# A change to a kernel

A Trainium2 kernel in Tile for eight cores. Each change is traced through the code before it is run; then its result is given, and at the end why.

## The reference

~~~python
import numpy as np
import jax
import jax.numpy as jnp
def _softmax(x, axis=-1):
    return jax.nn.softmax(x, axis=axis)
def _gelu(x):
    return jax.nn.gelu(x, approximate=True)
def _silu(x):
    return jax.nn.silu(x)
def _sigmoid(x):
    return jax.nn.sigmoid(x)
def _layernorm(x, axis=-1, eps=1e-05):
    m = jnp.mean(x, axis=axis, keepdims=True)
    v = jnp.var(x, axis=axis, keepdims=True)
    return (x - m) / jnp.sqrt(v + eps)
def _scatter_add(tgt, idx, src, axis=0):
    return tgt.at[idx].add(src)
def _segment_sum(src, seg, n):
    return jax.ops.segment_sum(src, seg, n)
kernel_name = 'mk_xattn_seq_d1_seqx_r4_17b4b7'
def setup_float32(seed: int=0):
    np.random.seed(seed)
    _w = jnp.asarray
    def _rec_inputs():
        import jax
        import jax.numpy as jnp
        _rk = jax.random.key(0)
        x = -0.000719 + 1.001 * jax.random.normal(jax.random.fold_in(_rk, 1), (8, 512, 320), jnp.float32)
        _lenS = 512 - jax.random.randint(jax.random.fold_in(_rk, 7), (8,), 0, max(1, 512 // 4) + 1, jnp.int32)
        _lenS2 = 512 - jax.random.randint(jax.random.fold_in(_rk, 8), (8,), 0, max(1, 512 // 4) + 1, jnp.int32)
        _ctx_2048P = jax.random.normal(jax.random.fold_in(_rk, 11), (8, 16, 512), jnp.float32)
        _ctx_2048c = jax.random.dirichlet(jax.random.fold_in(_rk, 511), 0.3 * jnp.ones((16,), jnp.float32), (8, 512))
        _ctx_2048t = jnp.einsum('bsk,bkd->bsd', _ctx_2048c, _ctx_2048P)
        _ctx_2048t = _ctx_2048t * jax.lax.rsqrt(jnp.mean(jnp.square(_ctx_2048t)) + 1e-12) * 0.953939
        ctx_2048 = 0.00257118 + 0.99863 * (_ctx_2048t + 0.3 * jax.random.normal(jax.random.fold_in(_rk, 611), (8, 512, 512), jnp.float32))
        fside_S_0 = jax.random.uniform(jax.random.fold_in(_rk, 12), (512,), jnp.float32, 0.0, 0.999706)
        return (x, ctx_2048, fside_S_0)
    x, ctx_2048, fside_S_0 = _rec_inputs()
    def _L0_xattn_setup():
        import jax, jax.numpy as jnp
        import numpy as np
        HEADS = 20
        NUM_TOKENS = 4
        IP_SCALE = 1.0
        SEM_SCALE = 0.5
        RESCALE = 1.0
        EPS = 1e-12
        def _l2norm(x, axis=-1):
            n = jnp.sqrt(jnp.sum(x * x, axis=axis, keepdims=True))
            return x / jnp.maximum(n, EPS)
        key = jax.random.key(0)
        ks = jax.random.split(key, 10)
        B, S, C = (2, 256, 320)
        T, E = (81, 512)
        inp = {'hidden_states': jax.random.normal(ks[0], (B, S, C), jnp.float32), 'encoder_hidden_states': jax.random.normal(ks[1], (B, T, E), jnp.float32), 'spatial_mask': jax.random.uniform(ks[2], (S,), jnp.float32), 'W_q': jax.random.normal(ks[3], (C, C), jnp.float32) * C ** (-0.5), 'W_k': jax.random.normal(ks[4], (E, C), jnp.float32) * E ** (-0.5), 'W_v': jax.random.normal(ks[5], (E, C), jnp.float32) * E ** (-0.5), 'W_k_ip': jax.random.normal(ks[6], (E, C), jnp.float32) * E ** (-0.5), 'W_v_ip': jax.random.normal(ks[7], (E, C), jnp.float32) * E ** (-0.5), 'W_out': jax.random.normal(ks[8], (C, C), jnp.float32) * C ** (-0.5), 'b_out': jnp.zeros((C,), jnp.float32)}
        return inp
    _L0_xattn_all = _L0_xattn_setup()
    _L0_xattn_in = {k: v for k, v in _L0_xattn_all.items() if k in ('W_q', 'W_k', 'W_v', 'W_k_ip', 'W_v_ip', 'W_out', 'b_out')}
    del _L0_xattn_all
    return {'x': x, 'ctx_2048': ctx_2048, 'fside_S_0': fside_S_0, 'L0_xattn_W_q': _L0_xattn_in['W_q'], 'L0_xattn_W_k': _L0_xattn_in['W_k'], 'L0_xattn_W_v': _L0_xattn_in['W_v'], 'L0_xattn_W_k_ip': _L0_xattn_in['W_k_ip'], 'L0_xattn_W_v_ip': _L0_xattn_in['W_v_ip'], 'L0_xattn_W_out': _L0_xattn_in['W_out'], 'L0_xattn_b_out': _L0_xattn_in['b_out']}
def reference_float32(x, ctx_2048, fside_S_0, L0_xattn_W_q, L0_xattn_W_k, L0_xattn_W_v, L0_xattn_W_k_ip, L0_xattn_W_v_ip, L0_xattn_W_out, L0_xattn_b_out):
    import jax
    import jax.numpy as jnp
    def _L0_xattn_ref(hidden_states, encoder_hidden_states, spatial_mask, W_q, W_k, W_v, W_k_ip, W_v_ip, W_out, b_out):
        import jax, jax.numpy as jnp
        import numpy as np
        HEADS = 20
        NUM_TOKENS = 4
        IP_SCALE = 1.0
        SEM_SCALE = 0.5
        RESCALE = 1.0
        EPS = 1e-12
        def _l2norm(x, axis=-1):
            n = jnp.sqrt(jnp.sum(x * x, axis=axis, keepdims=True))
            return x / jnp.maximum(n, EPS)
        B, S, C = hidden_states.shape
        H = HEADS
        Dh = C // H
        attn_scale = Dh ** (-0.5)
        residual = hidden_states
        text_ehs = encoder_hidden_states[:, :-NUM_TOKENS]
        ip_ehs = encoder_hidden_states[:, -NUM_TOKENS:]
        def heads(x):
            return x.reshape(B, -1, H, Dh).transpose(0, 2, 1, 3)
        q = heads(hidden_states @ W_q)
        k_t = heads(text_ehs @ W_k)
        v_t = heads(text_ehs @ W_v)
        scores_t = jnp.einsum('bhsd,bhtd->bhst', q, k_t) * attn_scale
        probs_t = jax.nn.softmax(scores_t, axis=-1)
        text_out = jnp.einsum('bhst,bhtd->bhsd', probs_t, v_t)
        text_out = text_out.transpose(0, 2, 1, 3).reshape(B, S, C)
        k_ip = heads(ip_ehs @ W_k_ip)
        v_ip = heads(ip_ehs @ W_v_ip)
        attn_scores = jnp.einsum('bhsd,bhnd->bhsn', q, k_ip) * attn_scale
        qsem = jnp.einsum('bhst,bte->bhse', probs_t, text_ehs)
        qsem = _l2norm(qsem)
        ip_n = _l2norm(ip_ehs)
        sem = jnp.einsum('bhse,bne->bhsn', qsem, ip_n)
        sem = jax.lax.stop_gradient(sem)
        fused = attn_scores + SEM_SCALE * sem
        probs_ip = jax.nn.softmax(fused, axis=-1)
        probs_ip = probs_ip * spatial_mask[None, None, :, None]
        ip_out = jnp.einsum('bhsn,bhnd->bhsd', probs_ip, v_ip)
        ip_out = ip_out.transpose(0, 2, 1, 3).reshape(B, S, C)
        out = text_out + IP_SCALE * ip_out
        out = out @ W_out + b_out
        out = out + residual
        return out / RESCALE
    x = _L0_xattn_ref(x, ctx_2048, fside_S_0, L0_xattn_W_q, L0_xattn_W_k, L0_xattn_W_v, L0_xattn_W_k_ip, L0_xattn_W_v_ip, L0_xattn_W_out, L0_xattn_b_out)
    return x
_drawn_inputs = setup_float32
def setup_float32(seed=0):
    import zlib
    import numpy as np
    out = dict(_drawn_inputs(seed))
    spreads = {'L0_xattn_b_out': (0.0, 0.1)}
    factors = {}
    for name, (base, spread) in spreads.items():
        noise = np.random.default_rng([zlib.crc32(name.encode()), seed]).standard_normal(out[name].shape)
        drawn = base * np.exp(spread * noise) if base else spread * noise
        out[name] = jnp.asarray(drawn.astype(out[name].dtype))
    for name, factor in factors.items():
        out[name] = (out[name] * factor).astype(out[name].dtype)
    return out
def setup_inputs():
    return {k: jnp.asarray(v).astype(jnp.bfloat16) for k, v in setup_float32(0).items()}
def reference(**inputs):
    out = reference_float32(**{k: v.astype(jnp.float32) for k, v in inputs.items()})
    return jax.tree.map(lambda v: v.astype(jnp.bfloat16), out)
~~~

## The kernel

This version passes the check below.

~~~python
import numpy as np
import ml_dtypes
import concourse.bass as bass
from concourse import mybir
from contextlib import ExitStack
F32 = mybir.dt.float32
BF = mybir.dt.bfloat16
I32 = mybir.dt.int32
ACT = mybir.ActivationFunctionType
ALU = mybir.AluOpType
AX = mybir.AxisListType
ENG = mybir.EngineType
HEADS = [0, 2, 4, 6, 1, 3, 5, 7, 8, 10, 12, 14, 9, 11, 13, 15, 16, 18, 17, 19]
BLK = [0, 0, 1, 1, 2]
TK = [128, 128, 128, 124]
NU = 20
GUARD_STEP = 7
BOUND2 = 120.0 ** 2
def input_shard_spec():
    return {
        "x": (("core_a", "core_b", "hbm"), None, None),
        "ctx_2048": (("core_a", "core_b", "hbm"), None, None),
    }
def _const():
    ident = np.eye(128, dtype=np.float32)
    ind = np.zeros((128, 32), np.float32)
    mq = np.zeros((128, 3, 20), np.float32)
    mv = np.zeros((128, 3, 20), np.float32)
    par = np.zeros((128, 5), np.float32)
    one = np.zeros((128, 5), np.float32)
    for p in range(128):
        ind[p, p // 32] = 1.0
        for blk in range(3):
            c = blk * 128 + (p if blk < 2 else p % 64)
            mq[p, blk, c // 16] = 1
            if blk < 2 or p < 64:
                mv[p, blk, c // 16] = 1
        g, odd = p // 32, (p // 16) % 2
        for quad in range(5):
            want = quad % 2 if quad < 4 else (0 if g < 2 else 1)
            par[p, quad] = 1.0 if odd == want else 0.0
            one[p, quad] = 1.0 if (odd != want and p % 16 == 0) else 0.0
    f = np.concatenate([mq.reshape(128, 60), mv.reshape(128, 60), par, one], 1)
    b = np.concatenate([ident, ind], 1)
    return b.astype(ml_dtypes.bfloat16), f.astype(np.float32)
def kernel(tc, ins, outs):
    nc = tc.nc
    with ExitStack() as st:
        _body(tc, nc, ins, outs[0], st)
def _body(tc, nc, ins, out, st):
    x, ctx, fs = ins["x"], ins["ctx_2048"], ins["fside_S_0"]
    Wq, Wk, Wv = ins["L0_xattn_W_q"], ins["L0_xattn_W_k"], ins["L0_xattn_W_v"]
    Wki, Wvi = ins["L0_xattn_W_k_ip"], ins["L0_xattn_W_v_ip"]
    Wo, bo = ins["L0_xattn_W_out"], ins["L0_xattn_b_out"]
    b_np, f_np = _const()
    b_d = nc.inline_tensor(b_np, name="c_ident")
    f_d = nc.inline_tensor(f_np, name="c_masks")
    PS = bass.MemoryType.PSUM
    pe, dve, act, pool = nc.tensor, nc.vector, nc.scalar, nc.gpsimd
    cst = st.enter_context(tc.tile_pool(name="cst", bufs=1))
    wk = st.enter_context(tc.tile_pool(name="wk", bufs=3))
    fw = st.enter_context(tc.tile_pool(name="fw", bufs=2))
    def ct(shape, dt, name):
        return cst.tile(shape, dt, name=name)
    ctx_sb = ct([128, 4, 512], BF, "ctx_sb")
    x_sb = ct([128, 4, 384], BF, "x_sb")
    wq_sb = ct([128, 3, 384], BF, "wq_sb")
    wk_sb = ct([128, 4, 384], BF, "wk_sb")
    wvg_sb = ct([128, 4, 324], BF, "wvg_sb")
    wki_sb = ct([128, 4, 384], BF, "wki_sb")
    wvi_sb = ct([128, 4, 384], BF, "wvi_sb")
    wf_sb = ct([128, 4, 320], BF, "wf_sb")
    fs_sb = ct([128, 4], BF, "fs_sb")
    cb = ct([128, 160], BF, "cb")
    fm = ct([128, 130], F32, "fm")
    ident, ind = cb[:, 0:128], cb[:, 128:160]
    ctxT = ct([128, 4, 512], BF, "ctxT")
    xT = ct([128, 3, 512], BF, "xT")
    qM = ct([128, 5, 512], BF, "qM")
    kM = ct([128, 5, 512], BF, "kM")
    sq = ct([128, 2, 5, 512], BF, "sq")
    M = ct([128, 4, 512], BF, "M")
    VG = ct([128, 4, 20, 32], BF, "VG")
    E21 = ct([128, 32], BF, "E21")
    ones = ct([128, 128], BF, "ones")
    warm = ct([128, 512], BF, "warm")
    kbd = ct([128, 3, 20, 4], BF, "kbd")
    vbd = ct([128, 3, 20, 4], BF, "vbd")
    ipsq = ct([128, 4, 4], BF, "ipsq")
    ipr = ct([128, 4], F32, "ipr")
    fs32 = ct([128, 4], F32, "fs32")
    gm = ct([128, 8], F32, "gm")
    okb = ct([128, 2], BF, "okb")
    cnt = ct([1, 4], F32, "cnt")
    flag = ct([1, 1], I32, "flag")
    Fs = [ct([128, 512], BF, "F%d" % i) for i in range(2)]
    def r4(w):
        return w.rearrange("(k p) c -> p k c", p=128)
    sy, sc_ = nc.sync, nc.scalar
    sc_.dma_start(cb[:], b_d[:, :])
    sy.dma_start(ctx_sb[:, 0, :], ctx[0, 0:128, :])
    sc_.dma_start(ctx_sb[:, 1, :], ctx[0, 128:256, :])
    sy.dma_start(ctx_sb[:, 2, :], ctx[0, 256:384, :])
    sc_.dma_start(ctx_sb[:, 3, :], ctx[0, 384:512, :])
    pool.dma_start(fm[:], f_d[:, :])
    sy.dma_start(wk_sb[:, :, 0:320], r4(Wk[:, :]))
    sc_.dma_start(x_sb[:, :, 0:320], r4(x[0]))
    sy.dma_start(wq_sb[:, 0:2, 0:320], r4(Wq[0:256, :]))
    sc_.dma_start(wq_sb[0:64, 2, 0:320], Wq[256:320, :])
    sy.dma_start(wvg_sb[:, :, 0:320], r4(Wv[:, :]))
    dve.memset(warm[:], 0.0)
    pool.memset(x_sb[:, :, 320:384], 0.0)
    pool.memset(wq_sb[64:128, 2, 0:320], 0.0)
    pool.memset(ones[:], 1.0)
    pool.memset(E21[:], 0.0)
    pool.memset(E21[:, 21:22], 1.0)
    pool.memset(VG[:], 0.0)
    pool.memset(VG[:, :, :, 16:17], 1.0)
    pool.memset(wf_sb[:, 2:4, :], 0.0)
    for F in Fs:
        pool.memset(F[:, 320:512], 0.0)
        pool.memset(F[:, 464:465], 1.0)
    sy.dma_start(wki_sb[:, :, 0:320], r4(Wki[:, :]))
    sy.dma_start(wvi_sb[:, :, 0:320], r4(Wvi[:, :]))
    sy.dma_start(wf_sb[:, 0:2, :], r4(Wo[0:256, :]))
    sy.dma_start(wf_sb[0:64, 2, :], Wo[256:320, :])
    sy.dma_start(wf_sb[80:81, 3, :], bo[:].rearrange("(o c) -> o c", o=1))
    sy.dma_start(fs_sb[:], fs[:].rearrange("(k p) -> p k", p=128))
    for w in (wk_sb, wq_sb, wki_sb, wvi_sb):
        pool.tensor_copy(w[:, :, 320:384], w[:, :, 256:320])
    act.preload_act_table_set("natural_log_exp_and_others")
    yp = st.enter_context(tc.tile_pool(name="yp", bufs=3, space=PS))
    op = st.enter_context(tc.tile_pool(name="op", bufs=1, space=PS))
    evs = [0]
    def evac(o, i):
        evs[0] += 1
        (dve.tensor_copy if evs[0] % 2 else act.copy)(o, i)
    def kq(blk, tk, tq):
        def lhs(w, kc):
            return w[:, kc, blk * 128:(blk + 1) * 128]
        quads = [q for q in range(5) if BLK[q] == blk]
        for kc in range(4):
            pe.matmul(tk[:], lhs(wk_sb, kc), ctxT[:, kc, :], start=kc == 0, stop=kc == 3)
        for i, q in enumerate(quads):
            p, o = fm[:, 120 + q:121 + q], fm[:, 125 + q:126 + q]
            if i == 0:
                dve.tensor_scalar(kM[:, q, :], tk[:], p, o, ALU.mult, ALU.add)
            else:
                act.activation(kM[:, q, :], tk[:], ACT.Identity, bias=o, scale=p)
        for kc in range(3):
            pe.matmul(tq[:], lhs(wq_sb, kc), xT[:, kc, :], start=kc == 0, stop=kc == 2)
        for i, q in enumerate(quads):
            p = fm[:, 120 + q:121 + q]
            if i == 0:
                dve.tensor_scalar(qM[:, q, :], tq[:], p, None, ALU.mult)
            else:
                act.mul(qM[:, q, :], tq[:], p)
        for q in quads:
            pool.tensor_tensor(sq[:, 0, q, :], kM[:, q, :], kM[:, q, :], ALU.mult)
            pool.tensor_tensor(sq[:, 1, q, :], qM[:, q, :], qM[:, q, :], ALU.mult)
    def ytile(shape, dt=F32):
        return yp.tile(shape, dt, name="y", tag="y")
    def gram(j):
        n = 128 * (j + 1)
        t = ytile([128, 512])
        for ec in range(4):
            pe.matmul(t[:, :n], ctxT[:, ec, j * 128:(j + 1) * 128], ctxT[:, ec, 0:n], start=ec == 0, stop=ec == 3)
        dve.tensor_copy(M[:, j, n - 128:n], t[:, n - 128:n])
        if j:
            act.mul(M[:, j, 0:n - 128], t[:, 0:n - 128], 2.0)
    def ipnorm():
        pool.tensor_tensor(ipsq[:], ctxT[:, :, 508:512], ctxT[:, :, 508:512], ALU.mult)
        pool.tensor_copy(wvg_sb[:, :, 320:324], ctxT[:, :, 508:512])
        t = ytile([128, 4])
        for ec in range(4):
            pe.matmul(t[:], ones[:], ipsq[:, ec, :], start=ec == 0, stop=ec == 3)
        dve.tensor_scalar(ipr[:], t[:], 1e-24, float(2.0 ** 20), ALU.max, ALU.mult)
        act.activation(ipr[:], ipr[:], ACT.Ln)
        act.activation(ipr[:], ipr[:], ACT.Exp, scale=-0.5)
        dve.tensor_scalar(ipr[:], ipr[:], 1024.0, None, ALU.mult)
    def vg(tb):
        t = ytile([128, 324])
        for ec in range(4):
            pe.matmul(t[:], ctxT[:, ec, tb * 128:(tb + 1) * 128], wvg_sb[:, ec, :], start=ec == 0, stop=ec == 3)
        act.copy(VG[:, tb, :, 0:16], t[:, 0:320].rearrange("p (h d) -> p h d", h=20))
        dve.tensor_tensor(VG[:, tb, :, 17:21], t[:, 320:324].unsqueeze(1).broadcast_to([128, 20, 4]),
                          ipr[:].unsqueeze(1).broadcast_to([128, 20, 4]), ALU.mult)
    def ipw():
        dve.tensor_copy(fs32[:], fs_sb[:])
        for (w, bd, off) in ((wki_sb, kbd, 0), (wvi_sb, vbd, 60)):
            t = ytile([128, 3, 4])
            for blk in range(3):
                for ec in range(4):
                    pe.matmul(t[:, blk, :], w[:, ec, blk * 128:blk * 128 + 128], ctxT[:, ec, 508:512], start=ec == 0, stop=ec == 3)
            for blk in range(3):
                dve.tensor_tensor(
                    bd[:, blk, :, :],
                    fm[:, off + blk * 20:off + blk * 20 + 20].unsqueeze(2).broadcast_to([128, 20, 4]),
                    t[:, blk, :].unsqueeze(1).broadcast_to([128, 20, 4]), ALU.mult)
        t = ytile([128, 320])
        for kc in range(3):
            pe.matmul(t[0:80, :], vbd[:, kc, :, :].rearrange("p u n -> p (u n)"), wf_sb[:, kc, :], start=kc == 0, stop=kc == 2)
        act.copy(wf_sb[0:80, 3, :], t[0:80, :])
    P, Z, R, O = {}, {}, {}, {}
    def scores(u, pt=None):
        sb, quad = divmod(u, 5)
        S = sp.tile([128, 4, 512], F32, name="S", tag="S")
        for tb in range(4):
            for g in range(4):
                pe.matmul(S[:, g, tb * 128:(tb + 1) * 128],
                          kM[32 * g:32 * g + 32, quad, tb * 128:(tb + 1) * 128],
                          qM[32 * g:32 * g + 32, quad, sb * 128:(sb + 1) * 128],
                          start=True, stop=True, tile_position=(32 * g, 0))
        if pt is None:
            pt = wk.tile([128, 4, 4, 128], BF, name="P", tag="P")
        P[u] = pt
        for hf in range(2):
            act.activation(pt[:, 2 * hf:2 * hf + 2, :, :].rearrange("p g t s -> p g (t s)"),
                           S[:, 2 * hf:2 * hf + 2, :], ACT.Exp, scale=0.25)
    def Y(u, i):
        y = ytile([128, 512])
        m = TK[i]
        for j in range(i, 4):
            k = TK[j]
            pe.matmul(y[:m, :].rearrange("p (g s) -> p g s", g=4), M[:k, j, i * 128:i * 128 + m], P[u][:k, :, j, :],
                      start=j == i, stop=j == 3)
        dve.tensor_tensor(Z[u][:m, i, :].rearrange("p (g s) -> p g s", g=4),
                          y[:m, :].rearrange("p (g s) -> p g s", g=4), P[u][:m, :, i, :], ALU.mult)
    def ztile(u):
        Z[u] = wk.tile([128, 4, 512], BF, name="Z", tag="Z")
    def outp(u):
        sb, quad = divmod(u, 5)
        o = op.tile([128, 128], F32, name="O", tag="O")
        for j in range(4):
            k = TK[j]
            for g in range(4):
                pe.matmul(o[32 * g:32 * g + 32, :], VG[:k, j, HEADS[quad * 4 + g], :], P[u][:k, g, j, :],
                          start=j == 0, stop=False, tile_position=(0, 32 * g))
        for j in range(4):
            k = TK[j]
            for g in range(4):
                pe.matmul(o[32 * g:32 * g + 32, :], E21[:k, :], Z[u][:k, j, g * 128:(g + 1) * 128],
                          start=False, stop=j == 3, tile_position=(0, 32 * g))
        if sb not in R:
            R[sb] = fw.tile([128, 5, 128], BF, name="R", tag="R")
        act.copy(R[sb][:, quad, :], o[:])
    fin = {}
    def fin0(sb):
        d = fin[sb] = {}
        t = ytile([128, 20, 32], BF)
        for quad in range(5):
            if quad < 4:
                b, a = divmod(quad, 2)
                dst = t[:, b * 8:b * 8 + 8, :].rearrange("p (g a) r -> p a g r", a=2)[:, a]
            else:
                dst = t[:, 16:20, :].rearrange("p (g a) r -> p a g r", a=2)
            pe.transpose(dst, R[sb][:, quad, :], ident)
        T = d["T"] = fw.tile([128, 20, 32], BF, name="Tt", tag="Tt")
        act.copy(T[:], t[:])
        i = ytile([128, 80])
        for quad in range(5):
            pe.matmul(i[:], qM[:, quad, sb * 128:(sb + 1) * 128], kbd[:, BLK[quad], :, :].rearrange("p u n -> p (u n)"),
                      start=quad == 0, stop=quad == 4)
        ips = d["ips"] = fw.tile([128, 80], F32, name="ips", tag="ips")
        act.copy(ips[:], i[:])
    def fin1(sb):
        d = fin[sb]
        T, F = d["T"], Fs[sb % 2]
        sc = d["sc"] = fw.tile([128, 8, 20], F32, name="sc", tag="sc")
        rden, n2, L, r, w = [sc[:, i, :] for i in range(5)]
        dve.reciprocal(rden, T[:, :, 16])
        dve.tensor_tensor(n2, T[:, :, 21], rden, ALU.mult)
        dve.tensor_tensor(n2, n2, rden, ALU.mult)
        dve.tensor_scalar(n2, n2, 1e-24, float(2.0 ** 20), ALU.max, ALU.mult)
        act.activation(L, n2, ACT.Ln)
        act.activation(r, L, ACT.Exp, scale=-0.5)
        dve.tensor_tensor(F[:, 0:320].rearrange("p (u d) -> p u d", u=20), T[:, :, 0:16],
                          rden.unsqueeze(2).broadcast_to([128, 20, 16]), ALU.mult)
    def fin2(sb):
        d = fin[sb]
        T, ips, sc = d["T"], d["ips"], d["sc"]
        big = d["big"] = fw.tile([128, 3, 20, 4], F32, name="big", tag="big")
        rden, n2, L, r, w, mx, sm, rs = [sc[:, i, :] for i in range(8)]
        sem, f1, ee = big[:, 0], big[:, 1], big[:, 2]
        fl = "p u n -> p (u n)"
        dve.tensor_tensor(w, r, rden, ALU.mult)
        dve.tensor_tensor(sem, T[:, :, 17:21], w.unsqueeze(2).broadcast_to([128, 20, 4]), ALU.mult)
        dve.tensor_scalar(sem, sem, float(2.0 ** -10), float(-2.0 ** -10), ALU.min, ALU.max)
        dve.scalar_tensor_tensor(f1.rearrange(fl), sem.rearrange(fl), 2048.0, ips[:], ALU.mult, ALU.add)
        dve.tensor_reduce(mx, f1, AX.X, ALU.max)
        dve.tensor_tensor(f1, f1, mx.unsqueeze(2).broadcast_to([128, 20, 4]), ALU.subtract)
        act.activation(ee, f1, ACT.Exp, scale=0.25)
    def fin3(sb):
        d = fin[sb]
        sc, ee, F = d["sc"], d["big"][:, 2], Fs[sb % 2]
        sm, rs = sc[:, 6, :], sc[:, 7, :]
        dve.tensor_reduce(sm, ee, AX.X, ALU.add)
        dve.reciprocal(rs, sm)
        dve.tensor_scalar(rs, rs, fs32[:, sb:sb + 1], None, ALU.mult)
        dve.tensor_tensor(F[:, 384:464].rearrange("p (u n) -> p u n", u=20), ee,
                          rs.unsqueeze(2).broadcast_to([128, 20, 4]), ALU.mult)
    def fin4(sb):
        d = fin[sb]
        F = Fs[sb % 2]
        t = ytile([128, 4, 128], BF)
        for i in range(4):
            pe.transpose(t[:, i, :], F[:, i * 128:(i + 1) * 128], ident)
        FT = d["FT"] = fw.tile([128, 4, 128], BF, name="FT", tag="FT")
        act.copy(FT[:], t[:])
    def fin5(sb):
        FT = fin[sb]["FT"]
        o = ytile([128, 320])
        for i in range(4):
            pe.matmul(o[:], FT[:, i, :], wf_sb[:, i, :], start=i == 0, stop=i == 3)
        mine = fw.tile([128, 320], BF, name="mine", tag="mine")
        dve.tensor_tensor(mine[:], o[:], x_sb[:, sb, 0:320], ALU.add)
        ev = fw.tile([128, 8, 320], BF, name="ev", tag="ev")
        with tc.collective(replica_groups=[list(range(8))], shared_outs=[ev[:]], sems=1) as cc:
            (recv,) = cc.sems
            inc = cc.remote_dma_broadcast_einops(ev[:], mine[:], remote_sem=recv, repeat="R p f -> S p R f")
            cc.wait_inc(recv, inc, acquire=[ev[:]])
        nc.sync.dma_start(out[:, sb * 128:(sb + 1) * 128, :].rearrange("r p c -> p r c"), ev[:])
    def guard_norms():
        for z in range(2):
            for part in range(2):
                t = ytile([128, 512])
                for g in range(4):
                    pe.matmul(t[32 * g:32 * g + 32, :], ind, sq[:, z, g if part == 0 else 4, :], start=True, stop=True,
                              tile_position=(0, 32 * g))
                dve.tensor_reduce(gm[:, part * 2 + z:part * 2 + z + 1], t[:], AX.X, ALU.max)
    def guard_ok():
        for part in range(2):
            dve.tensor_tensor(gm[:, 4 + part:5 + part], gm[:, 2 * part:2 * part + 1], gm[:, 2 * part + 1:2 * part + 2], ALU.mult)
        dve.tensor_scalar(okb[:], gm[:, 4:6], BOUND2, None, ALU.is_le)
    def guard_flag():
        t = ytile([32, 2])
        pe.matmul(t[:], ones[:, 0:32], okb[:], start=True, stop=True, tile_position=(0, 0))
        dve.tensor_reduce(cnt[:, 0:1], t[0:1, :], AX.X, ALU.add)
        dve.tensor_scalar(flag[:], cnt[:, 0:1], 255.5, None, ALU.is_lt)
    def fallback():
        mx = ct([128, 4], F32, "mx")
        W = ct([128, 128], BF, "Wm")
        for quad in range(5):
            for sb in range(4):
                S = sp.tile([128, 4, 512], F32, name="S", tag="S")
                for g in range(4):
                    pe.matmul(S[:, g, 0:508], qM[32 * g:32 * g + 32, quad, sb * 128:(sb + 1) * 128],
                              kM[32 * g:32 * g + 32, quad, 0:508], start=True, stop=True, tile_position=(32 * g, 0))
                dve.tensor_reduce(mx[:], S[:, :, 0:508], AX.X, ALU.max)
                dve.memset(W[:], 0.0)
                for g in range(4):
                    want = quad % 2 if quad < 4 else (0 if g < 2 else 1)
                    r = 32 * g + 16 * (1 - want)
                    dve.tensor_scalar(W[:, r:r + 1], mx[:, g:g + 1], -1.0, None, ALU.mult)
                t = ytile([128, 128], BF)
                pe.transpose(t[:], W[:], ident)
                v = qM[:, quad, sb * 128:(sb + 1) * 128]
                dve.tensor_tensor(v, v, t[:], ALU.add)
        g = GUARD_STEP
        for u in range(g + 2):
            scores(u, P[u] if u >= g else None)
            if u <= g:
                if u < g:
                    ztile(u)
                for i in range(4):
                    Y(u, i)
            if u < g:
                outp(u)
    steps = {u: [[], []] for u in range(NU + 1)}
    steps[1][0] = [lambda: kq(2, ytile([128, 512]), ytile([128, 512]))]
    steps[1][1] = [ipw]
    steps[4][1] = [guard_norms]
    steps[5][0] = [guard_ok]
    steps[5][1] = [guard_flag]
    for sb in range(3):
        b = GUARD_STEP + 1 if sb == 0 else 5 * sb + 6
        steps[b][0].append(lambda sb=sb: fin0(sb))
        steps[b + 1][0].append(lambda sb=sb: fin1(sb))
        steps[b + 2][0].append(lambda sb=sb: fin2(sb))
        steps[b + 3][0].append(lambda sb=sb: (fin3(sb), fin4(sb)))
        steps[b + 3][1].append(lambda sb=sb: fin5(sb))
    def man():
        return tc.manual_schedule(engines={ENG.PE, ENG.Activation, ENG.DVE})
    def step(u):
        if u + 1 < NU:
            scores(u + 1)
        ztile(u)
        Y(u, 0)
        for f in steps[u][0]:
            f()
        Y(u, 1)
        Y(u, 2)
        Y(u, 3)
        if u in (4, 5):
            outp(u - 1)
            for f in steps[u][1]:
                f()
        else:
            for f in steps[u][1]:
                f()
            outp(u - 1)
    with man():
        with tc.tile_pool(name="pp", bufs=4, space=PS) as pp:
            def ptile(shape, dt):
                return pp.tile(shape, dt, name="pt", tag="pt")
            t = ptile([128, 512], F32)
            for _ in range(8):
                pe.matmul(t[:], warm[:, 0:128], warm[:], start=True, stop=True)
            for tb in range(4):
                t = ptile([128, 4, 128], BF)
                for ec in range(4):
                    pe.transpose(t[:, ec, :], ctx_sb[:, tb, ec * 128:(ec + 1) * 128], ident)
                evac(ctxT[:, :, tb * 128:(tb + 1) * 128], t[:])
            for sb in range(4):
                t = ptile([128, 3, 128], BF)
                for kc in range(3):
                    pe.transpose(t[:, kc, :], x_sb[:, sb, kc * 128:(kc + 1) * 128], ident)
                evac(xT[:, :, sb * 128:(sb + 1) * 128], t[:])
            kq(0, ptile([128, 512], F32), ptile([128, 512], F32))
        sp = st.enter_context(tc.tile_pool(name="sp", bufs=1, space=PS, reuse_waits="tile"))
        gram(3)
        scores(0)
        gram(2)
        gram(1)
        gram(0)
        ipnorm()
        scores(1)
        ztile(0)
        Y(0, 3)
        Y(0, 2)
        kq(1, ytile([128, 512]), ytile([128, 512]))
        Y(0, 1)
        Y(0, 0)
        for tb in range(4):
            vg(tb)
        for u in range(1, GUARD_STEP + 1):
            step(u)
    fv = nc.values_load(flag[0:1, 0:1], engines=[ENG.PE, ENG.Activation, ENG.DVE, ENG.Pool])
    with tc.If(fv != 0):
        fallback()
    with man():
        for u in range(GUARD_STEP + 1, NU):
            step(u)
        outp(NU - 1)
        fin0(3)
        fin1(3)
        fin2(3)
        fin3(3)
        fin4(3)
        fin5(3)
~~~

## The check

Each version is built for the chip and then run in the instruction-level simulator with its race detector on. The run must end, and the outputs must be finite and agree with the reference within bounds. A version can fail by a data race, a semaphore race, a deadlock, NaN or inf, wrong values, a read of memory that it has not written, or a refusal by the build. The simulator fills memory that was never written with NaN and refuses most reads of bytes that still belong to an earlier tile. Tile gives a tile its slot at its first write; tiles of one tag take their slots in the order in which the code first writes them, while other ready work may be reordered; a deadlock over slots is found when the kernel is built. The race detector takes semaphore waits and drains, with what follows from them, as order. Queue order serves between TensorE's matmuls and transposes, except in the row-tile case below; on another engine it does not order a compute instruction's write after an earlier compute instruction's read, whatever the distance. It also counts as data races, when nothing orders them, two engines on one PSUM bank and 32-partition quadrant, reads included; two matmuls from different row tiles of one tiling mode into one bank and quadrant; and two Pool instructions in which different Q7 cores both read or both write the same 16 partitions, the cores being counted from each operand's start partition. A wait on an engine's compute instruction covers its earlier compute instructions. Most reads of SBUF or PSUM bytes last written under another tensor's name are refused, padding included.

## Change 1, to the kernel above

~~~diff
--- before.py
+++ after.py
@@ -14,7 +14,7 @@
 BLK = [0, 0, 1, 1, 2]
 TK = [128, 128, 128, 124]
 NU = 20
-GUARD_STEP = 7
+GUARD_STEP = 5
 BOUND2 = 120.0 ** 2
 def input_shard_spec():
     return {
@@ -76,9 +76,11 @@
     ident, ind = cb[:, 0:128], cb[:, 128:160]
     ctxT = ct([128, 4, 512], BF, "ctxT")
     xT = ct([128, 3, 512], BF, "xT")
-    qM = ct([128, 5, 512], BF, "qM")
+    qM = ct([128, 4, 5, 128], BF, "qM")
     kM = ct([128, 5, 512], BF, "kM")
     sq = ct([128, 2, 5, 512], BF, "sq")
+    R = ct([128, 20, 128], BF, "R")
+    W = ct([128, 5, 128], BF, "W")
     M = ct([128, 4, 512], BF, "M")
     VG = ct([128, 4, 20, 32], BF, "VG")
     E21 = ct([128, 32], BF, "E21")
@@ -117,6 +119,7 @@
     pool.memset(VG[:], 0.0)
     pool.memset(VG[:, :, :, 16:17], 1.0)
     pool.memset(wf_sb[:, 2:4, :], 0.0)
+    pool.memset(W[:], 0.0)
     for F in Fs:
         pool.memset(F[:, 320:512], 0.0)
         pool.memset(F[:, 464:465], 1.0)
@@ -152,12 +155,12 @@
         for i, q in enumerate(quads):
             p = fm[:, 120 + q:121 + q]
             if i == 0:
-                dve.tensor_scalar(qM[:, q, :], tq[:], p, None, ALU.mult)
+                dve.tensor_scalar(qM[:, :, q, :], tq[:].rearrange("p (b s) -> p b s", b=4), p, None, ALU.mult)
             else:
-                act.mul(qM[:, q, :], tq[:], p)
+                act.mul(qM[:, :, q, :], tq[:].rearrange("p (b s) -> p b s", b=4), p)
         for q in quads:
             pool.tensor_tensor(sq[:, 0, q, :], kM[:, q, :], kM[:, q, :], ALU.mult)
-            pool.tensor_tensor(sq[:, 1, q, :], qM[:, q, :], qM[:, q, :], ALU.mult)
+            act.activation(sq[:, 1, q, :].rearrange("p (b s) -> p b s", b=4), qM[:, :, q, :], ACT.Square)
     def ytile(shape, dt=F32):
         return yp.tile(shape, dt, name="y", tag="y")
     def gram(j):
@@ -182,7 +185,10 @@
         t = ytile([128, 324])
         for ec in range(4):
             pe.matmul(t[:], ctxT[:, ec, tb * 128:(tb + 1) * 128], wvg_sb[:, ec, :], start=ec == 0, stop=ec == 3)
-        act.copy(VG[:, tb, :, 0:16], t[:, 0:320].rearrange("p (h d) -> p h d", h=20))
+        act.copy(VG[:, tb, 0:16, 0:16].rearrange("p (b a g) d -> p b a g d", b=2, a=2),
+                 t[:, 0:256].rearrange("p (b g a d) -> p b a g d", b=2, g=4, a=2))
+        act.copy(VG[:, tb, 16:20, 0:16].rearrange("p (a g) d -> p a g d", a=2),
+                 t[:, 256:320].rearrange("p (g a d) -> p a g d", g=2, a=2))
         dve.tensor_tensor(VG[:, tb, :, 17:21], t[:, 320:324].unsqueeze(1).broadcast_to([128, 20, 4]),
                           ipr[:].unsqueeze(1).broadcast_to([128, 20, 4]), ALU.mult)
     def ipw():
@@ -201,49 +207,50 @@
         for kc in range(3):
             pe.matmul(t[0:80, :], vbd[:, kc, :, :].rearrange("p u n -> p (u n)"), wf_sb[:, kc, :], start=kc == 0, stop=kc == 2)
         act.copy(wf_sb[0:80, 3, :], t[0:80, :])
-    P, Z, R, O = {}, {}, {}, {}
-    def scores(u, pt=None):
-        sb, quad = divmod(u, 5)
+    P, Z = {}, {}
+    def scores_at(kq_, qq_, pt):
         S = sp.tile([128, 4, 512], F32, name="S", tag="S")
         for tb in range(4):
             for g in range(4):
-                pe.matmul(S[:, g, tb * 128:(tb + 1) * 128],
-                          kM[32 * g:32 * g + 32, quad, tb * 128:(tb + 1) * 128],
-                          qM[32 * g:32 * g + 32, quad, sb * 128:(sb + 1) * 128],
+                pe.matmul(S[:, g, tb * 128:(tb + 1) * 128], kq_(32 * g, tb), qq_(32 * g),
                           start=True, stop=True, tile_position=(32 * g, 0))
-        if pt is None:
-            pt = wk.tile([128, 4, 4, 128], BF, name="P", tag="P")
-        P[u] = pt
         for hf in range(2):
             act.activation(pt[:, 2 * hf:2 * hf + 2, :, :].rearrange("p g t s -> p g (t s)"),
                            S[:, 2 * hf:2 * hf + 2, :], ACT.Exp, scale=0.25)
-    def Y(u, i):
+    def scores(u):
+        sb, quad = divmod(u, 5)
+        if u not in P:
+            P[u] = wk.tile([128, 4, 4, 128], BF, name="P", tag="P")
+        scores_at(lambda r, tb: kM[r:r + 32, quad, tb * 128:(tb + 1) * 128], lambda r: qM[r:r + 32, sb, quad, :], P[u])
+    def Y_at(p, z, i):
         y = ytile([128, 512])
         m = TK[i]
         for j in range(i, 4):
             k = TK[j]
-            pe.matmul(y[:m, :].rearrange("p (g s) -> p g s", g=4), M[:k, j, i * 128:i * 128 + m], P[u][:k, :, j, :],
+            pe.matmul(y[:m, :].rearrange("p (g s) -> p g s", g=4), M[:k, j, i * 128:i * 128 + m], p[:k, :, j, :],
                       start=j == i, stop=j == 3)
-        dve.tensor_tensor(Z[u][:m, i, :].rearrange("p (g s) -> p g s", g=4),
-                          y[:m, :].rearrange("p (g s) -> p g s", g=4), P[u][:m, :, i, :], ALU.mult)
-    def ztile(u):
-        Z[u] = wk.tile([128, 4, 512], BF, name="Z", tag="Z")
-    def outp(u):
-        sb, quad = divmod(u, 5)
+        dve.tensor_tensor(z[:m, i, :].rearrange("p (g s) -> p g s", g=4),
+                          y[:m, :].rearrange("p (g s) -> p g s", g=4), p[:m, :, i, :], ALU.mult)
+    def Y(u, i):
+        if u not in Z:
+            Z[u] = wk.tile([128, 4, 512], BF, name="Z", tag="Z")
+        Y_at(P[u], Z[u], i)
+    def outp_at(p, z, v, r):
         o = op.tile([128, 128], F32, name="O", tag="O")
         for j in range(4):
             k = TK[j]
             for g in range(4):
-                pe.matmul(o[32 * g:32 * g + 32, :], VG[:k, j, HEADS[quad * 4 + g], :], P[u][:k, g, j, :],
+                pe.matmul(o[32 * g:32 * g + 32, :], v(k, j, g), p[:k, g, j, :],
                           start=j == 0, stop=False, tile_position=(0, 32 * g))
         for j in range(4):
             k = TK[j]
             for g in range(4):
-                pe.matmul(o[32 * g:32 * g + 32, :], E21[:k, :], Z[u][:k, j, g * 128:(g + 1) * 128],
+                pe.matmul(o[32 * g:32 * g + 32, :], E21[:k, :], z[:k, j, g * 128:(g + 1) * 128],
                           start=False, stop=j == 3, tile_position=(0, 32 * g))
-        if sb not in R:
-            R[sb] = fw.tile([128, 5, 128], BF, name="R", tag="R")
-        act.copy(R[sb][:, quad, :], o[:])
+        act.copy(r, o[:])
+    def outp(u):
+        sb, quad = divmod(u, 5)
+        outp_at(P[u], Z[u], lambda k, j, g: VG[:k, j, quad * 4 + g, :], R[:, u, :])
     fin = {}
     def fin0(sb):
         d = fin[sb] = {}
@@ -254,50 +261,54 @@
                 dst = t[:, b * 8:b * 8 + 8, :].rearrange("p (g a) r -> p a g r", a=2)[:, a]
             else:
                 dst = t[:, 16:20, :].rearrange("p (g a) r -> p a g r", a=2)
-            pe.transpose(dst, R[sb][:, quad, :], ident)
+            pe.transpose(dst, R[:, sb * 5 + quad, :], ident)
         T = d["T"] = fw.tile([128, 20, 32], BF, name="Tt", tag="Tt")
         act.copy(T[:], t[:])
         i = ytile([128, 80])
         for quad in range(5):
-            pe.matmul(i[:], qM[:, quad, sb * 128:(sb + 1) * 128], kbd[:, BLK[quad], :, :].rearrange("p u n -> p (u n)"),
+            pe.matmul(i[:], qM[:, sb, quad, :], kbd[:, BLK[quad], :, :].rearrange("p u n -> p (u n)"),
                       start=quad == 0, stop=quad == 4)
         ips = d["ips"] = fw.tile([128, 80], F32, name="ips", tag="ips")
         act.copy(ips[:], i[:])
     def fin1(sb):
         d = fin[sb]
+        e = dve if sb == 3 else pool
         T, F = d["T"], Fs[sb % 2]
         sc = d["sc"] = fw.tile([128, 8, 20], F32, name="sc", tag="sc")
         rden, n2, L, r, w = [sc[:, i, :] for i in range(5)]
         dve.reciprocal(rden, T[:, :, 16])
-        dve.tensor_tensor(n2, T[:, :, 21], rden, ALU.mult)
-        dve.tensor_tensor(n2, n2, rden, ALU.mult)
-        dve.tensor_scalar(n2, n2, 1e-24, float(2.0 ** 20), ALU.max, ALU.mult)
+        e.tensor_tensor(n2, T[:, :, 21], rden, ALU.mult)
+        e.tensor_tensor(n2, n2, rden, ALU.mult)
+        e.tensor_scalar(n2, n2, 1e-24, float(2.0 ** 20), ALU.max, ALU.mult)
         act.activation(L, n2, ACT.Ln)
         act.activation(r, L, ACT.Exp, scale=-0.5)
-        dve.tensor_tensor(F[:, 0:320].rearrange("p (u d) -> p u d", u=20), T[:, :, 0:16],
+        e.tensor_tensor(F[:, 0:320].rearrange("p (u d) -> p u d", u=20), T[:, :, 0:16],
                           rden.unsqueeze(2).broadcast_to([128, 20, 16]), ALU.mult)
     def fin2(sb):
         d = fin[sb]
+        e = dve if sb == 3 else pool
         T, ips, sc = d["T"], d["ips"], d["sc"]
         big = d["big"] = fw.tile([128, 3, 20, 4], F32, name="big", tag="big")
         rden, n2, L, r, w, mx, sm, rs = [sc[:, i, :] for i in range(8)]
         sem, f1, ee = big[:, 0], big[:, 1], big[:, 2]
         fl = "p u n -> p (u n)"
-        dve.tensor_tensor(w, r, rden, ALU.mult)
-        dve.tensor_tensor(sem, T[:, :, 17:21], w.unsqueeze(2).broadcast_to([128, 20, 4]), ALU.mult)
-        dve.tensor_scalar(sem, sem, float(2.0 ** -10), float(-2.0 ** -10), ALU.min, ALU.max)
-        dve.scalar_tensor_tensor(f1.rearrange(fl), sem.rearrange(fl), 2048.0, ips[:], ALU.mult, ALU.add)
+        e.tensor_scalar(w, r, 2048.0, None, ALU.mult)
+        e.tensor_tensor(w, w, rden, ALU.mult)
+        e.tensor_tensor(sem, T[:, :, 17:21], w.unsqueeze(2).broadcast_to([128, 20, 4]), ALU.mult)
+        e.tensor_scalar(sem, sem, 2.0, -2.0, ALU.min, ALU.max)
+        e.tensor_tensor(f1.rearrange(fl), sem.rearrange(fl), ips[:], ALU.add)
         dve.tensor_reduce(mx, f1, AX.X, ALU.max)
-        dve.tensor_tensor(f1, f1, mx.unsqueeze(2).broadcast_to([128, 20, 4]), ALU.subtract)
+        e.tensor_tensor(f1, f1, mx.unsqueeze(2).broadcast_to([128, 20, 4]), ALU.subtract)
         act.activation(ee, f1, ACT.Exp, scale=0.25)
     def fin3(sb):
         d = fin[sb]
+        e = dve if sb == 3 else pool
         sc, ee, F = d["sc"], d["big"][:, 2], Fs[sb % 2]
         sm, rs = sc[:, 6, :], sc[:, 7, :]
         dve.tensor_reduce(sm, ee, AX.X, ALU.add)
         dve.reciprocal(rs, sm)
-        dve.tensor_scalar(rs, rs, fs32[:, sb:sb + 1], None, ALU.mult)
-        dve.tensor_tensor(F[:, 384:464].rearrange("p (u n) -> p u n", u=20), ee,
+        e.tensor_scalar(rs, rs, fs32[:, sb:sb + 1], None, ALU.mult)
+        e.tensor_tensor(F[:, 384:464].rearrange("p (u n) -> p u n", u=20), ee,
                           rs.unsqueeze(2).broadcast_to([128, 20, 4]), ALU.mult)
     def fin4(sb):
         d = fin[sb]
@@ -320,8 +331,8 @@
             inc = cc.remote_dma_broadcast_einops(ev[:], mine[:], remote_sem=recv, repeat="R p f -> S p R f")
             cc.wait_inc(recv, inc, acquire=[ev[:]])
         nc.sync.dma_start(out[:, sb * 128:(sb + 1) * 128, :].rearrange("r p c -> p r c"), ev[:])
-    def guard_norms():
-        for z in range(2):
+    def guard_norms(z):
+        if True:
             for part in range(2):
                 t = ytile([128, 512])
                 for g in range(4):
@@ -339,66 +350,72 @@
         dve.tensor_scalar(flag[:], cnt[:, 0:1], 255.5, None, ALU.is_lt)
     def fallback():
         mx = ct([128, 4], F32, "mx")
-        W = ct([128, 128], BF, "Wm")
-        for quad in range(5):
-            for sb in range(4):
+        pt = ct([128, 4, 4, 128], BF, "ptmp")
+        zt = ct([128, 4, 512], BF, "ztmp")
+        q5 = ct([128, 5, 128], BF, "q5")
+        k1 = ct([128, 512], BF, "k1")
+        q1 = ct([128, 128], BF, "q1")
+        v1 = ct([128, 4, 4, 32], BF, "v1")
+        r1 = ct([128, 128], BF, "r1")
+        with tc.For_i(0, 4, 1) as sb:
+            cur = qM[:, bass.ds(sb, 1), :, :].rearrange("p o q s -> p (o q) s")
+            dve.tensor_copy(q5[:], cur)
+            for quad in range(5):
                 S = sp.tile([128, 4, 512], F32, name="S", tag="S")
                 for g in range(4):
-                    pe.matmul(S[:, g, 0:508], qM[32 * g:32 * g + 32, quad, sb * 128:(sb + 1) * 128],
+                    pe.matmul(S[:, g, 0:508], q5[32 * g:32 * g + 32, quad, :],
                               kM[32 * g:32 * g + 32, quad, 0:508], start=True, stop=True, tile_position=(32 * g, 0))
                 dve.tensor_reduce(mx[:], S[:, :, 0:508], AX.X, ALU.max)
-                dve.memset(W[:], 0.0)
                 for g in range(4):
                     want = quad % 2 if quad < 4 else (0 if g < 2 else 1)
                     r = 32 * g + 16 * (1 - want)
-                    dve.tensor_scalar(W[:, r:r + 1], mx[:, g:g + 1], -1.0, None, ALU.mult)
+                    dve.tensor_scalar(W[:, quad, r:r + 1], mx[:, g:g + 1], -1.0, None, ALU.mult)
                 t = ytile([128, 128], BF)
-                pe.transpose(t[:], W[:], ident)
-                v = qM[:, quad, sb * 128:(sb + 1) * 128]
-                dve.tensor_tensor(v, v, t[:], ALU.add)
+                pe.transpose(t[:], W[:, quad, :], ident)
+                dve.tensor_tensor(q5[:, quad, :], q5[:, quad, :], t[:], ALU.add)
+            dve.tensor_copy(cur, q5[:])
+        with tc.For_i(0, 5, 1) as qd:
+            dve.tensor_copy(k1[:], kM[:, bass.ds(qd, 1), :].rearrange("p o s -> p (o s)"))
+            dve.tensor_copy(q1[:], qM[:, 0, bass.ds(qd, 1), :].rearrange("p o s -> p (o s)"))
+            dve.tensor_copy(v1[:], VG[:, :, bass.ds(qd * 4, 4), :])
+            scores_at(lambda r, tb: k1[r:r + 32, tb * 128:(tb + 1) * 128], lambda r: q1[r:r + 32, :], pt)
+            for i in range(4):
+                Y_at(pt, zt, i)
+            outp_at(pt, zt, lambda k, j, g: v1[:k, j, g, :], r1[:])
+            dve.tensor_copy(R[:, bass.ds(qd, 1), :].rearrange("p o s -> p (o s)"), r1[:])
         g = GUARD_STEP
-        for u in range(g + 2):
-            scores(u, P[u] if u >= g else None)
-            if u <= g:
-                if u < g:
-                    ztile(u)
-                for i in range(4):
-                    Y(u, i)
-            if u < g:
-                outp(u)
-    steps = {u: [[], []] for u in range(NU + 1)}
+        scores(g)
+        scores(g + 1)
+        for i in range(4):
+            Y(g, i)
+    steps = {u: [[], [], [], []] for u in range(NU + 1)}
     steps[1][0] = [lambda: kq(2, ytile([128, 512]), ytile([128, 512]))]
-    steps[1][1] = [ipw]
-    steps[4][1] = [guard_norms]
-    steps[5][0] = [guard_ok]
-    steps[5][1] = [guard_flag]
+    steps[1][3] = [ipw]
+    steps[2][3] = [lambda: guard_norms(0)]
+    steps[3][3] = [lambda: guard_norms(1)]
+    steps[4][1] = [guard_ok]
+    steps[4][3] = [guard_flag]
     for sb in range(3):
-        b = GUARD_STEP + 1 if sb == 0 else 5 * sb + 6
+        b = 5 * sb + 6
         steps[b][0].append(lambda sb=sb: fin0(sb))
-        steps[b + 1][0].append(lambda sb=sb: fin1(sb))
-        steps[b + 2][0].append(lambda sb=sb: fin2(sb))
-        steps[b + 3][0].append(lambda sb=sb: (fin3(sb), fin4(sb)))
-        steps[b + 3][1].append(lambda sb=sb: fin5(sb))
+        steps[b + 1][2].append(lambda sb=sb: fin1(sb))
+        steps[b + 2][1].append(lambda sb=sb: fin2(sb))
+        steps[b + 3][1].append(lambda sb=sb: fin3(sb))
+        steps[b + 4][0].append(lambda sb=sb: fin4(sb))
+        steps[b + 4][2].append(lambda sb=sb: fin5(sb))
     def man():
         return tc.manual_schedule(engines={ENG.PE, ENG.Activation, ENG.DVE})
     def step(u):
         if u + 1 < NU:
             scores(u + 1)
-        ztile(u)
-        Y(u, 0)
-        for f in steps[u][0]:
+        for i in range(3):
+            Y(u, i)
+            for f in steps[u][i]:
+                f()
+        Y(u, 3)
+        outp(u - 1)
+        for f in steps[u][3]:
             f()
-        Y(u, 1)
-        Y(u, 2)
-        Y(u, 3)
-        if u in (4, 5):
-            outp(u - 1)
-            for f in steps[u][1]:
-                f()
-        else:
-            for f in steps[u][1]:
-                f()
-            outp(u - 1)
     with man():
         with tc.tile_pool(name="pp", bufs=4, space=PS) as pp:
             def ptile(shape, dt):
@@ -425,7 +442,6 @@
         gram(0)
         ipnorm()
         scores(1)
-        ztile(0)
         Y(0, 3)
         Y(0, 2)
         kq(1, ytile([128, 512]), ytile([128, 512]))
@@ -435,13 +451,16 @@
             vg(tb)
         for u in range(1, GUARD_STEP + 1):
             step(u)
-    fv = nc.values_load(flag[0:1, 0:1], engines=[ENG.PE, ENG.Activation, ENG.DVE, ENG.Pool])
+    fv = nc.values_load(flag[0:1, 0:1], engines=[ENG.PE, ENG.Activation, ENG.DVE, ENG.Pool, ENG.SP])
     with tc.If(fv != 0):
         fallback()
     with man():
         for u in range(GUARD_STEP + 1, NU):
             step(u)
         outp(NU - 1)
+        for fl in steps[NU]:
+            for f in fl:
+                f()
         fin0(3)
         fin1(3)
         fin2(3)
~~~

### Trace

1. The diff, hunk by hunk.
 - `GUARD_STEP` goes from 7 to 5.
 - `qM` becomes `[128, 4, 5, 128]`; `R` and `W` become constants; `W` gets a Pool memset.
 - `kq` writes `qM[:, :, q, :]`; the query square moves to ScalarE.
 - `vg` copies V into `VG` in permuted head order, with two copies.
 - `scores`, `Y` and `outp` split into `_at` forms; `Z` tiles are made lazily; `R` is indexed by `u`.
 - `fin0` reads the new layouts; `fin1` to `fin3` run on Pool for sb 0 to 2, and the clip is rescaled.
 - `guard_norms` takes `z`; `fallback` uses two `For_i` loops.
 - `steps` has four places per step; `fin4` and `fin5` move to b + 4.
 - `values_load` adds SP; `steps[NU]` runs at the tail.

2. Layout of `qM`. The writer reads `tq[:]` as `p (b s)`, b = 4, so query s lands at block s // 128. `scores` reads `qM[r:r+32, sb, quad, :]` and `fin0` reads `qM[:, sb, quad, :]`, both 128 contiguous elements. For u = 0 that is block 0, quad 0; u = 7 gives (1, 2); u = 19 gives (3, 4). `kq(0)` writes quads 0 and 1, `kq(1)` quads 2 and 3, `kq(2)` quad 4 at step 1. `scores(4)` is issued in step 3. Every read has an earlier writer.

3. Does the permuted `VG` agree with `HEADS`? The destination index is b*8 + a*4 + g and the source head b*8 + g*2 + a. Slots 0 to 3 hold 0, 2, 4, 6; slots 4 to 7 hold 1, 3, 5, 7; slots 8 to 11 hold 8, 10, 12, 14. The tail gives 16, 18, 17, 19. That is `HEADS` exactly. Columns 16 to 20 are equal for all heads, so order does not matter there.

4. Is the five-dimensional copy legal? The destination (b, a, g) has steps 256, 128, 32 and merges to 16 by 32. The source steps are 128, 16, 32, 1, with counts 2, 2, 4, 16, and do not merge, so the PSUM read has four free dims. The Trainium skill's SBUF page gives an operand one start address and step/count pairs in a 4-D layout, with the partition count carried separately; four free dims fit that form. The Vector pages show that some instructions use 3-D patterns (`tensor_tensor`). The Trainium skill does not say which form ACTIVATE takes, so this remains the riskiest operand.

5. Guard timing. `guard_norms(0)` runs at the end of step 2, `guard_norms(1)` at step 3; all five quads of `sq` are written by step 1's `kq(2)`. The four columns part*2 + z of `gm` are filled before `guard_ok` at step 4 place 1, and `guard_flag` follows at step 4 place 3. `flag` is written before the load after step 5. The ScalarE square reads and writes SBUF with matching `[128, 4, 128]` shapes, so nothing is left unwritten.

6. Slots of `P` and `Z`, three each. Step 1 makes P[2], with P[0] and P[1] live; `outp(0)` ends step 1. Step 2 makes P[3] in P[0]'s slot. Step 10 makes P[11] in P[8]'s slot, whose last reader `outp(8)` ended step 9. Step 18 makes P[19] in P[16]'s slot after `outp(16)` in step 17. `Z[u]` needs the slot of `Z[u-3]`, whose `outp` was two steps earlier. First writes follow release in program order, so no cycle forms. `Z[0]` now arises in `Y(0, 3)`, its first write.

7. State at the If. Steps 1 to 5 have made P[6], Z[5] and R[0..4]. `fallback` rebuilds R[0..4] in its second loop through `qd`, then rewrites P[5], P[6] and Z[5] by `scores(5)`, `scores(6)` and `Y(5, i)`. Step 6 wants exactly these. Does `W` keep stale entries between blocks? Each quad rewrites the same four columns and every other column stays zero, so no. `v1` takes `VG` from qd*4, the permuted order, as `outp` does. In `zt` the last block writes 124 rows and 124 are read.

8. Would the branch be taken? The bound is the product of largest squared key and query norms against 14400, ordinary inputs stay below, so the flag should be 0. The branch must still build: the dynamic slices are on free dims with `bass.ds`, rearranged by merging a size-one dim. PSUM pools use four banks for `S`, three for `y`, one for `O`, unchanged. SBUF growth is about 17 KiB against roughly 208 KiB usable, with present constants far below half of that.

9. Pool in the tail chain. Operands `T`, `sc`, `F`, `ips`, `big` and `fs32` are all SBUF; PSUM is read only by ScalarE copies beforehand, so GpSimd's lack of PSUM access is respected. All start at partition 0, so each Q7 core handles its own 16 partitions in every one of these instructions. DVE `reciprocal` and the reductions alternate with Pool, ordered by semaphores that Tile makes from the accesses. `fin1` to `fin3` write `F[:, 0:320]` and `F[:, 384:464]`; the rest comes from the memsets. `fin4` at b + 4 depends on both.

10. Numbers in `fin2`. Before, sem was clipped to ±2^-10 and multiplied by 2048, giving ±2. Now `w` carries 2048 and the clip is ±2. The values agree but for rounding in fp32.

11. Schedule of the finals. sb 0 has b = 6: `fin0` reads R[0..4], complete after step 5. sb 1 has b = 11 and reads R[5..9], with `outp(9)` in step 10. sb 2 has b = 16 and reads R[10..14]; its `fin4` and `fin5` fall in `steps[20]`, which exists, since the range is NU + 1, and the new tail loop runs it. Is the final `R[15..19]` complete? `outp(19)` precedes `fin0(3)`. `fw` has two slots per tag and at most two blocks overlap. `Fs[1]` is rewritten by `fin1(3)` after `fin4(1)` at step 15.

12. PSUM across row tiles. In `scores_at`, row tile 32g writes only `S[:, g, ...]`, one 2 KiB bank, as the PSUM page requires. `outp_at` uses column tiles in distinct quadrants of one bank. No new bank sharing appears; `y` tiles go on having one bank each.

13. Weighing. Indices, tags and producers agree throughout. The riskiest new access is the four-free-dim read of `t[:, 0:256]` in `vg`, covered by the 4-D operand layout as far as the printed facts go; next is the build of dynamic loops inside the If, for which SP now also has the loaded value. The forecast is a pass, with a build refusal as the main remaining risk.

Verdict before the run: it passes the check (chance of passing: 66 in 100).

### Result

The version passed the check.

## Why change 1 passed

A near version gave wrong values:

~~~text
AssertionError: relative error 5.021723e-01 > 2e-2
assert 0.5021722776511768 < 0.02
~~~

From that version to this one:

~~~diff
--- before.py
+++ after.py
@@ -459,4 +459,7 @@
             step(u)
         outp(NU - 1)
+        for fl in steps[NU]:
+            for f in fl:
+                f()
         fin0(3)
         fin1(3)
~~~

The easiest place to break was the shifted schedule of the last looped block. With `b = 5 * sb + 6`, sb 2 has b = 16, and `fin4` and `fin5` now go to `steps[b + 4]`, which is `steps[20]`. The loop `for u in range(GUARD_STEP + 1, NU)` ends at step 19, because NU is 20. The list for key 20 exists, since `steps` is built over `range(NU + 1)`, so appending to it raises no error; nothing in the main loop calls it.

The added tail loop `for fl in steps[NU]:` runs both entries after `outp(NU - 1)`. `fin5` holds the block's only broadcast and its only store to `out`.

The near version lacks just that loop. On every core `fin4(2)` and `fin5(2)` never run, so rows 256 to 383 of all eight batches, 128 of 512, are never stored. If the error is a ratio of norms, an untouched quarter that counts as zero would give near sqrt(1/4) = 0.5; the message shows 0.5022. Neither that formula nor what those bytes held is printed; the figure fits zeros.

In the earlier kernel the last place was `steps[b + 3]`, key 19, which the loop reached. The deciding rule is the code's own loop bound.

On a chip. No chip run of this version is shown, and a pass in the simulator leaves that open.

The trace in hindsight. Step 11 decided it: it placed `fin4` and `fin5` of sb 2 in `steps[20]` and named the tail loop that runs them.

Step 6 is false at "`outp(0)` ends step 1": `steps[1][3]` holds `ipw`, which follows `outp(0)`. Step 8 is false at "about 17 KiB": the net growth is 15,616 bytes per partition, 15.25 KiB. Its "rearranged by merging a size-one dim" does not hold for every dynamic slice either: `VG[:, :, bass.ds(qd * 4, 4), :]` is four wide and is not rearranged.

The pass settles the doubt of step 4, the copy with four free dims, and that of step 8, that the dynamic loops inside the If build; both had rested on a guess. The branch was likely not taken, in which case the pass does not test the values of `fallback`.

To carry over. When a change moves deferred calls to a later step, compute the largest key for the last block and compare it with the last step the loop executes; a list that exists for that key does not mean that it is called.
